# A change to a kernel

A Trainium2 kernel in Tile for eight cores. Each change is traced through the code before it is run; then its result is given, and at the end why.

## The inputs

From the reference program:

~~~python
kernel_name = 'mk_conv_attn_hybrid_d2_conv_nhwc384_r4_f24f1f'
~~~

The reference program's inputs, by name, type and shape, before any split over the cores:

~~~text
x: bfloat16 [32, 16, 16, 96]
L0_conv_w_qkv: bfloat16 [96, 288]
L0_conv_b_qkv: bfloat16 [288]
L0_conv_w_proj: bfloat16 [96, 96]
L0_conv_b_proj: bfloat16 [96]
L1_attn_qkv_w: bfloat16 [96, 288]
L1_attn_qkv_b: bfloat16 [288]
L1_attn_proj_w: bfloat16 [96, 96]
L1_attn_proj_b: bfloat16 [96]
L1_attn_lambda_k1: bfloat16 [12, 8]
L1_attn_lambda_v1: bfloat16 [12, 8]
L1_attn_lambda_k2: bfloat16 [12, 8]
L1_attn_lambda_v2: bfloat16 [12, 8]
L1_ffn_gate_w: bfloat16 [96, 4]
L1_ffn_gate_b: bfloat16 [4]
L1_ffn_w1: bfloat16 [4, 96, 384]
L1_ffn_b1: bfloat16 [4, 384]
L1_ffn_w2: bfloat16 [4, 384, 96]
L1_ffn_b2: bfloat16 [4, 96]
~~~

## The kernel

This version passes the check below.

~~~python
import math
from contextlib import ExitStack
import numpy as np
import ml_dtypes
import concourse.bass as bass
import concourse.tile as tile
from concourse import mybir
from concourse.libnrt import ArmIdentity
from concourse.kernels.custom_comms.operand import get_peer_info
F32 = mybir.dt.float32
BF16 = mybir.dt.bfloat16
I32 = mybir.dt.int32
AF = mybir.ActivationFunctionType
OP = mybir.AluOpType
AX = mybir.AxisListType
PSUM = bass.MemoryType.PSUM
C = 96
NH = 12
HD = 8
NE = 4
HID = 384
SCALE = HD ** -0.5
LAMBDA_INIT = 0.8 - 0.6 * math.exp(-0.3 * (2 - 1))
_PA = {ArmIdentity(k, n=128).logical: ArmIdentity(k, n=128).pa for k in range(128)}
NCH = 2
T = 512
WARM = (0, 0, 0)
LIMIT = 1e30
ONE2 = 1.0019378662109375
def input_shard_spec():
    return {"x": (("core_a", "core_b", "hbm"), None, None, None)}
def _consts():
    f = np.zeros((128, 96 * 3 + 4 + 24), np.float32)
    i = np.arange(96)
    same = (i[:, None] // HD) == (i[None, :] // HD)
    d = (i[:, None] % HD).astype(np.float64) - (i[None, :] % HD)
    f[:96, 0:96] = np.where(same, np.exp(-(d ** 2) / (2 * 0.5 ** 2)), 0.0)
    f[:96, 96:192] = same
    f[:96, 192:288] = np.where((i[:, None] // 3) == (i[None, :] // 3), -1.0 / 768.0, 0.0)
    for hh in range(4):
        f[:96, 288 + hh] = ((i // HD) % 4) == hh
    f[:24, 292:316] = -np.eye(24)
    b = np.zeros((128, 128 * 3 + 2), np.float32)
    b[:, 0:128] = np.eye(128)
    for im in range(2):
        for w in range(2):
            for r in range(8):
                for u in range(2):
                    for hh in range(2):
                        p = ((im * 16 + w * 8 + r) * 2 + u) * 2 + hh
                        q = ((im * 2 + w) * 2 + u) * 16 + r * 2 + hh
                        b[p, 128 + q] = 1.0
    for w in range(2):
        for j in range(4):
            for rh in range(16):
                b[w * 64 + j * 16 + rh, 256 + j * 32 + w * 16 + rh] = 1.0
    b[0:64, 384] = 1.0
    b[64:128, 385] = 1.0
    return f, b.astype(ml_dtypes.bfloat16)
def kernel(tc, ins, outs):
    nc = tc.nc
    out = outs[0]
    fc_np, bc_np = _consts()
    fc_d = nc.inline_tensor(fc_np, name="fconst")
    bc_d = nc.inline_tensor(bc_np, name="bconst")
    with ExitStack() as es:
        cst = es.enter_context(tc.tile_pool(name="cst", bufs=1))
        wk = es.enter_context(tc.tile_pool(name="wk", bufs=1))
        x_tm = [wk.tile([128, 4, C], BF16, name=f"x_tm{c}") for c in range(NCH)]
        xv = ins["x"].rearrange("(c i) h (w j) d -> c (i h w) (j d)", c=NCH, j=4)
        nc.sync.dma_start(out=x_tm[0][:].rearrange("p j c -> p (j c)"), in_=xv[0])
        nc.scalar.dma_start(out=x_tm[1][:].rearrange("p j c -> p (j c)"), in_=xv[1])
        bc = cst.tile([128, 386], BF16, name="bc")
        nc.sync.dma_start(out=bc[:], in_=bc_d[:, :])
        ident, permx, permo, ind = bc[:, 0:128], bc[:, 128:256], bc[:, 256:384], bc[:, 384:386]
        fc = cst.tile([128, 316], F32, name="fc")
        nc.scalar.dma_start(out=fc[:], in_=fc_d[:, :])
        gmask, bones, ggrp = fc[0:96, 0:96], fc[0:96, 96:192], fc[0:96, 192:288]
        hmask, selm = fc[0:96, 288:292], fc[0:24, 292:316]
        nc.scalar.preload_act_table_set("natural_log_exp_and_others")
        wq0 = cst.tile([96, 288], BF16, name="wq0")
        nc.sync.dma_start(out=wq0[:], in_=ins["L0_conv_w_qkv"][:, :])
        ws = [cst.tile([97, 2, 288], BF16, name=f"ws{c}") for c in range(NCH)]
        for c in range(NCH):
            nc.gpsimd.dma_start(out=ws[c][96:97], in_=ins["L0_conv_b_qkv"][None, None, :].broadcast_to([1, 2, 288]))
        wp0 = cst.tile([97, 96], BF16, name="wp0")
        nc.sync.dma_start(out=wp0[0:96, :], in_=ins["L0_conv_w_proj"][:, :])
        nc.sync.dma_start(out=wp0[96:97, :], in_=ins["L0_conv_b_proj"][None, :])
        lqkv = cst.tile([97, 288], BF16, name="lqkv")
        nc.sync.dma_start(out=lqkv[0:96, :], in_=ins["L1_attn_qkv_w"][:, :])
        nc.sync.dma_start(out=lqkv[96:97, :], in_=ins["L1_attn_qkv_b"][None, :])
        lam = cst.tile([96, 4], BF16, name="lam")
        wp1 = cst.tile([96, 96], BF16, name="wp1")
        t1 = [cst.tile([97, 2, 96], BF16, name=f"t1{c}") for c in range(NCH)]
        gw = cst.tile([97, NE], BF16, name="gw")
        w1 = cst.tile([97, NE, HID], BF16, name="w1")
        w2 = cst.tile([128, NE * 3, C], BF16, name="w2")
        b2blk = cst.tile([16, 4, C], BF16, name="b2blk")
        eps = cst.tile([128, 1], F32, name="eps")
        ones = cst.tile([128, 64], BF16, name="ones")
        vflat = [wk.tile([128, 4 * NH * 18], BF16, name=f"vbd{c}") for c in range(NCH)]
        vbd = [t[:].rearrange("p (g h u e) -> p g h u e", g=4, h=NH, u=2) for t in vflat]
        xn = [wk.tile([97, T], BF16, name=f"xn{c}") for c in range(NCH)]
        oT = [wk.tile([97, 4, 128], BF16, name=f"oT{c}") for c in range(NCH)]
        xaT = [wk.tile([97, 4, 128], BF16, name=f"xaT{c}") for c in range(NCH)]
        xfT = [wk.tile([97, 4, 128], BF16, name=f"xfT{c}") for c in range(NCH)]
        qa = [wk.tile([97, 4, 128], BF16, name=f"qa{c}") for c in range(NCH)]
        nc.vector.memset(eps[:], 1e-5)
        mhalf = cst.tile([128, 4], F32, name="mhalf")
        nc.vector.memset(mhalf[:], -0.5)
        ebase = cst.tile([128, 4, NE], F32, name="ebase")
        nc.vector.memset(ebase[:], math.e)
        wtile = cst.tile([128, 256], BF16, name="wtile")
        nc.vector.memset(wtile[:].bitcast(F32), ONE2)
        def one_row(eng, t):
            eng.memset(t.bitcast(F32), ONE2)
        one_row(nc.vector, ones[:])
        for c in range(NCH):
            one_row(nc.vector, xn[c][96:97, :])
        for c in range(NCH):
            nc.vector.memset(vflat[c][:].bitcast(F32), 0.0)
            for u in range(2):
                nc.vector.memset(vbd[c][u * 64:(u + 1) * 64, :, :, u, 8:9], 1.0)
        for t in (oT[0], xaT[0], oT[1], xaT[1], qa[0], qa[1], xfT[0], xfT[1]):
            one_row(nc.gpsimd, t[96:97].rearrange("p j t -> p (j t)"))
        for k, nme in enumerate(("k1", "v1", "k2", "v2")):
            nc.sync.dma_start(out=lam[:, k:k + 1], in_=ins["L1_attn_lambda_" + nme].rearrange("h (d o) -> (h d) o", o=1))
        nc.sync.dma_start(out=wp1[:], in_=ins["L1_attn_proj_w"][:, :])
        for c in range(NCH):
            nc.gpsimd.dma_start(out=t1[c][96:97], in_=ins["L1_attn_proj_b"][None, None, :].broadcast_to([1, 2, 96]))
        nc.sync.dma_start(out=gw[0:96, :], in_=ins["L1_ffn_gate_w"][:, :])
        nc.sync.dma_start(out=gw[96:97, :], in_=ins["L1_ffn_gate_b"][None, :])
        nc.sync.dma_start(out=w1[0:96, :, :], in_=ins["L1_ffn_w1"].rearrange("e d h -> d e h"))
        nc.gpsimd.dma_start(out=w1[96:97, :, :], in_=ins["L1_ffn_b1"][None, :, :])
        nc.gpsimd.dma_start(out=w2[:], in_=ins["L1_ffn_w2"].rearrange("e h d -> (e h) d").rearrange("(n p) d -> p n d", p=128))
        nc.gpsimd.memset(b2blk[:], 0.0)
        for j in range(4):
            nc.gpsimd.dma_start(out=b2blk[j * 4:(j + 1) * 4, j, :], in_=ins["L1_ffn_b2"][:, :])
        gm = cst.tile([96, 96], F32, name="gm")
        rcs = wk.tile([128, 4, NH, 2], F32, name="rcs")
        x2s = [wk.tile([128, 4, C], F32, name=f"x2_{c}") for c in range(NCH)]
        qT = [wk.tile([96, T], BF16, name=f"qT{c}") for c in range(NCH)]
        kT = [wk.tile([96, T], BF16, name=f"kT{c}") for c in range(NCH)]
        qx = [wk.tile([96, 4, T], BF16, name=f"qx{c}") for c in range(NCH)]
        sc = [wk.tile([128, 4, NE], F32, name=f"sc{c}") for c in range(NCH)]
        vare = wk.tile([128, 4], F32, name="vare")
        ge = [wk.tile([128, 4, NE], F32, name=f"ge{c}") for c in range(NCH)]
        gates = [wk.tile([128, 4, NE], F32, name=f"gt{c}") for c in range(NCH)]
        def setup(mm):
            lprod = cst.tile([96, 2], F32, name="lprod")
            nc.gpsimd.tensor_tensor(out=lprod[:], in0=lam[:, 0:4:2], in1=lam[:, 1:4:2], op=OP.mult)
            ps = mm()
            nc.tensor.matmul(ps[0:96, 0:2], lhsT=bones, rhs=lprod[:], start=True, stop=True)
            lexp = cst.tile([96, 2], F32, name="lexp")
            nc.scalar.activation(lexp[:], ps[0:96, 0:2], AF.Exp)
            lsc = cst.tile([96, 1], F32, name="lsc")
            nc.gpsimd.tensor_tensor(out=lsc[:], in0=lexp[:, 0:1], in1=lexp[:, 1:2], op=OP.subtract)
            nc.gpsimd.tensor_scalar(out=lsc[:], in0=lsc[:], scalar1=-SCALE, scalar2=SCALE * (1.0 - LAMBDA_INIT), op0=OP.mult, op1=OP.add)
            nc.gpsimd.tensor_scalar(out=gm[:], in0=gmask, scalar1=lsc[:, 0:1], scalar2=None, op0=OP.mult)
        def layernorm(src, c, nm, xT, mm, sl, late=False):
            st = wk.tile([128, 4, 6], F32, name=f"{nm}st{c}{sl}")
            mv = wk.tile([128, 4, 2], F32, name=f"{nm}mv{c}{sl}")
            for j in range(4):
                nc.vector.bn_stats(st[:, j, :], src[j])
            for j in range(4):
                nc.vector.bn_aggr(mv[:, j, :], st[:, j, :])
            rs = wk.tile([128, 4], F32, name=f"{nm}rs{c}{sl}")
            if late:
                nc.vector.tensor_scalar(out=vare[:], in0=mv[:, :, 1], scalar1=1e-5, scalar2=None, op0=OP.add)
                nc.gpsimd.tensor_tensor(out=rs[:], in0=vare[:], in1=mhalf[:], op=OP.pow)
            else:
                yield
                nc.scalar.activation(rs[:], mv[:, :, 1], AF.Ln, bias=eps[:, 0:1])
                nc.scalar.activation(rs[:], rs[:], AF.Exp, scale=-0.5)
            yield
            if not late:
                nb = wk.tile([128, 2], F32, name=f"{nm}nb{c}{sl}")
                nc.vector.scalar_tensor_tensor(out=nb[:], in0=mv[:, 2:4, 0], scalar=-1.0, in1=rs[:, 2:4], op0=OP.mult, op1=OP.mult)
            xh = [wk.tile([128, C], BF16, name=f"{nm}xh{c}{j}{sl}") for j in range(4)]
            pt = [mm(BF16) for _ in range(2)]
            for j in ((0, 1, 2, 3) if late else (0, 2, 1, 3)):
                if j < 2 or late:
                    nc.vector.tensor_scalar(out=xh[j][:], in0=src[j], scalar1=mv[:, j, 0:1], scalar2=rs[:, j:j + 1],
                                            op0=OP.subtract, op1=OP.mult)
                else:
                    nc.scalar.activation(xh[j][:], src[j], AF.Identity, bias=nb[:, j - 2:j - 1], scale=rs[:, j:j + 1])
            for j in range(4):
                nc.tensor.transpose(pt[j // 2][0:96, (j % 2) * 128:(j % 2 + 1) * 128], xh[j][:], ident)
            yield
            for half in range(2):
                o_ = xT[0:96, half * 2:half * 2 + 2, :].rearrange("p j t -> p (j t)")
                if half == 0 or late:
                    nc.vector.tensor_copy(out=o_, in_=pt[half][0:96, 0:256])
                else:
                    nc.scalar.copy(out=o_, in_=pt[half][0:96, 0:256])
            yield
        def prep(c, mm):
            x = x_tm[c]
            xsq = wk.tile([128, 4, C], BF16, name=f"xsq{c}")
            nc.scalar.activation(xsq[:, 0:2], x[:, 0:2], AF.Square)
            nc.vector.tensor_tensor(out=xsq[:, 2:4], in0=x[:, 2:4], in1=x[:, 2:4], op=OP.mult)
            pst = mm()
            for j in range(4):
                nc.tensor.matmul(pst[0:96, 0:2], lhsT=x[:, j, :], rhs=ind, start=(j == 0), stop=(j == 3))
            for j in range(4):
                nc.tensor.matmul(pst[0:96, 2:4], lhsT=xsq[:, j, :], rhs=ind, start=(j == 0), stop=(j == 3))
            sst = wk.tile([96, 4], F32, name=f"sst{c}")
            nc.vector.tensor_copy(out=sst[:], in_=pst[0:96, 0:4])
            yield
            pg = pst[0:96, 8:12]
            nc.tensor.matmul(pg, lhsT=ggrp, rhs=sst[:], start=True, stop=True)
            pt = mm(BF16)
            for j in range(4):
                nc.tensor.transpose(pt[0:96, j * 128:(j + 1) * 128], x[:, j, :], permx)
            gg = wk.tile([96, 4], F32, name=f"gg{c}")
            nc.vector.tensor_copy(out=gg[:], in_=pg)
            gv = wk.tile([96, 2], F32, name=f"gv{c}")
            for i in range(2):
                nc.vector.scalar_tensor_tensor(out=gv[:, i:i + 1], in0=gg[:, i:i + 1], scalar=gg[:, i:i + 1], in1=gg[:, 2 + i:3 + i], op0=OP.mult, op1=OP.add)
            nc.vector.tensor_scalar(out=gv[:], in0=gv[:], scalar1=0.0, scalar2=-1e-5, op0=OP.min, op1=OP.add)
            yield
            grs = wk.tile([96, 2], F32, name=f"grs{c}")
            ptv = pt[0:96, 0:512].rearrange("q (j i v h) -> q i v j h", j=4, i=2, v=4)
            xo = [xn[c][0:96, i * 256:(i + 1) * 256].rearrange("q (v j h) -> q v j h", v=4, j=4) for i in range(2)]
            nc.scalar.activation(xo[0], ptv[:, 0], AF.Identity, bias=gg[:, 0:1])
            nc.scalar.activation(grs[:], gv[:], AF.Ln, scale=-1.0)
            nc.scalar.activation(grs[:], grs[:], AF.Exp, scale=-0.5)
            nc.scalar.activation(xo[1], ptv[:, 1], AF.Identity, bias=gg[:, 1:2])
            yield
            pq, pk = [], []
            for i in range(2):
                nc.vector.tensor_scalar(out=ws[c][0:96, i, :], in0=wq0[:], scalar1=grs[:, i:i + 1], scalar2=None, op0=OP.mult)
            for i in range(2):
                xi = xn[c][:, i * 256:(i + 1) * 256]
                pq.append(mm())
                nc.tensor.matmul(pq[i][0:96, 0:256], lhsT=ws[c][:, i, 0:96], rhs=xi, start=True, stop=True)
                pk.append(mm())
                nc.tensor.matmul(pk[i][0:96, 0:256], lhsT=ws[c][:, i, 96:192], rhs=xi, start=True, stop=True)
            pv = mm()
            for i in range(2):
                for w in range(2):
                    nc.tensor.matmul(pv[:, (i * 2 + w) * 96:(i * 2 + w + 1) * 96], lhsT=xn[c][:, i * 256 + w * 128:i * 256 + (w + 1) * 128],
                                     rhs=ws[c][:, i, 192:288], start=True, stop=True)
            yield
            for i in range(2):
                cols = slice(i * 256, (i + 1) * 256)
                nc.scalar.activation(qT[c][:, cols], pq[i][0:96, 0:256], AF.Copy, scale=SCALE)
                nc.scalar.copy(out=kT[c][:, cols], in_=pk[i][0:96, 0:256])
                for hh in range(4):
                    eng = nc.gpsimd if hh == 3 else nc.vector
                    eng.tensor_scalar(out=qx[c][:, hh, cols], in0=qT[c][:, cols], scalar1=hmask[:, hh:hh + 1], scalar2=None, op0=OP.mult)
                yield
            for u in range(2):
                o_ = vbd[c][u * 64:(u + 1) * 64, :, :, u, 0:8]
                i_ = pv[u * 64:(u + 1) * 64, 0:384].rearrange("p (g h d) -> p g h d", g=4, h=NH)
                nc.vector.tensor_copy(out=o_, in_=i_)
            yield
        def win(i, fn):
            for w in range(2):
                for u in range(2):
                    fn(u, w, i * 256 + (w * 2 + u) * 64)
        def rowmax(c, i, mm):
            kx = wk.tile([96, 4, 256], BF16, name=f"kx{c}{i}")
            for hh in range(4):
                nc.vector.tensor_scalar(out=kx[:, hh, :], in0=kT[c][:, i * 256:(i + 1) * 256], scalar1=hmask[:, hh:hh + 1], scalar2=None, op0=OP.mult)
            mrow = wk.tile([24, 24, 128], BF16, name=f"mrow{c}{i}")
            mx = wk.tile([128, 3, 8], BF16, name=f"mx{c}{i}")
            for g in range(3):
                s = mm()
                win(i, lambda u, w, t0: nc.tensor.matmul(
                    s[u * 64:(u + 1) * 64, w * 256:(w + 1) * 256], lhsT=qT[c][g * 32:(g + 1) * 32, t0:t0 + 64],
                    rhs=kx[g * 32:(g + 1) * 32, :, t0 - i * 256:t0 - i * 256 + 64], start=True, stop=True))
                nc.vector.tensor_reduce(mx[:, g, :], s[:].rearrange("p (h s) -> p h s", s=64), axis=AX.X, op=OP.max)
            pm = mm(BF16)
            nc.tensor.transpose(pm[0:24, 0:128], mx[:].rearrange("p g h -> p (g h)"), ident)
            mT = wk.tile([24, 128], BF16, name=f"mT{c}{i}")
            nc.vector.tensor_copy(out=mT[:], in_=pm[0:24, 0:128])
            for k in range(24):
                nc.vector.tensor_scalar(out=mrow[:, k, :], in0=mT[:], scalar1=selm[:, k:k + 1], scalar2=None, op0=OP.mult)
            return mrow
        def scores(c, i, mm, sl=""):
            mrow = rowmax(c, i, mm) if sl else None
            p = wk.tile([128, 3, 2, 4, 64], BF16, name=f"p{c}{i}{sl}")
            for g in range(3):
                s = mm()
                win(i, lambda u, w, t0: nc.tensor.matmul(
                    s[u * 64:(u + 1) * 64, w * 256:(w + 1) * 256], lhsT=kT[c][g * 32:(g + 1) * 32, t0:t0 + 64],
                    rhs=qx[c][g * 32:(g + 1) * 32, :, t0:t0 + 64], start=True, stop=not sl))
                if sl:
                    for u in range(2):
                        nc.tensor.matmul(s[u * 64:(u + 1) * 64, :], lhsT=ones[0:24, 0:64],
                                         rhs=mrow[:, g * 8:(g + 1) * 8, u * 64:(u + 1) * 64], start=False, stop=True)
                nc.scalar.activation(p[:, g].rearrange("p w h t -> p (w h t)"), s[:], AF.Exp)
            return p
        def values(c, i, p, mm, sl=""):
            po = mm()
            for h in range(NH):
                for w in range(2):
                    nc.tensor.matmul(po[w * 64:(w + 1) * 64, h * 18:h * 18 + 18], lhsT=p[:, h // 4, w, h % 4, :],
                                     rhs=vbd[c][:, i * 2 + w, h, :, :], start=True, stop=True)
            pov = po[:, 0:216].rearrange("p (h u e) -> p h u e", u=2, e=9)
            rc = rcs[:, c * 2 + i]
            nc.vector.reciprocal(rc, pov[:, :, :, 8])
            o = [wk.tile([128, C], BF16, name=f"o{c}{i}{u}{sl}") for u in range(2)]
            for u in range(2):
                nc.vector.tensor_tensor(out=o[u][:].rearrange("p (h d) -> p h d", d=8), in0=pov[:, :, u, 0:8],
                                        in1=rc[:, :, u:u + 1].broadcast_to([128, NH, 8]), op=OP.mult)
            yield
            pt = mm(BF16)
            for u in range(2):
                nc.tensor.transpose(pt[0:96, u * 128:(u + 1) * 128], o[u][:], permo)
            o_ = oT[c][0:96, :, i * 64:(i + 1) * 64].rearrange("q j (r u h) -> q j r u h", u=2, h=2)
            i_ = pt[0:96, 0:256].rearrange("q (u j r h) -> q j r u h", u=2, j=4, h=2)
            nc.vector.tensor_copy(out=o_, in_=i_)
            yield
        def proj(c, out_j, stop):
            x = x_tm[c]
            for ps, js in out_j:
                nc.tensor.matmul(ps[:, 0:len(js) * 96], lhsT=ident, rhs=x[:, js[0]:js[-1] + 1, :].rearrange("p j c -> p (j c)"), start=True, stop=False)
                for k, j in enumerate(js):
                    nc.tensor.matmul(ps[:, k * 96:(k + 1) * 96], lhsT=oT[c][:, j, :], rhs=wp0[:], start=False, stop=stop and j == js[-1])
        fk = [wk.tile([128, 4, 192], BF16, name=f"fk{c}") for c in range(NCH)]
        def tail_a(c, mm, sl=""):
            px = [mm(), mm()]
            proj(c, [(px[0], (0, 1)), (px[1], (2, 3))], True)
            xT = xaT[c]
            yield from layernorm([px[j // 2][:, (j % 2) * 96:(j % 2 + 1) * 96] for j in range(4)], c, "a", xT, mm, sl)
            pkv = [mm() for _ in range(2)]
            ex = [wk.tile([128, 384], BF16, name=f"ex{c}{half}{sl}") for half in range(2)]
            for half in range(2):
                for jj in range(2):
                    nc.tensor.matmul(pkv[half][:, jj * 192:(jj + 1) * 192], lhsT=xT[:, half * 2 + jj, :], rhs=lqkv[:, 96:288], start=True, stop=True)
                nc.scalar.activation(ex[half][:], pkv[half][:, 0:384], AF.Exp)
            pq = mm()
            nc.tensor.matmul(pq[0:96, :], lhsT=lqkv[:, 0:96], rhs=xT[:].rearrange("p j t -> p (j t)"), start=True, stop=True)
            yield
            nc.scalar.copy(out=qa[c][0:96].rearrange("p j t -> p (j t)"), in_=pq[0:96, :])
            for half in range(2):
                nc.vector.tensor_scalar(out=ex[half][:], in0=ex[half][:], scalar1=1.0, scalar2=None, op0=OP.min)
                nc.vector.scalar_tensor_tensor(out=fk[c][:, half * 2:half * 2 + 2, :].rearrange("p j n -> p (j n)"), in0=pkv[half][:, 0:384],
                                               scalar=0.0, in1=ex[half][:], op0=OP.max, op1=OP.add)
            yield
        def tail_b(c, mm, sl="", late=False):
            px = [mm()] if late else [mm(), mm()]
            split = [(px[0], (0, 1, 2, 3))] if late else [(px[0], (0, 1)), (px[1], (2, 3))]
            src = [b[:, k * 96:(k + 1) * 96] for b, js in split for k in range(len(js))]
            proj(c, split, False)
            ag = wk.tile([96, 2, 96], BF16, name=f"ag{c}{sl}")
            for i in range(2):
                pa = mm()
                for j in range(4):
                    nc.tensor.matmul(pa[0:96, 0:96], lhsT=fk[c][i * 64:(i + 1) * 64, j, 96:192], rhs=fk[c][i * 64:(i + 1) * 64, j, 0:96],
                                     start=(j == 0), stop=(j == 3))
                nc.vector.tensor_tensor(out=ag[:, i, :], in0=pa[0:96, 0:96], in1=gm[:], op=OP.mult)
            yield
            pt1 = mm()
            for i in range(2):
                nc.tensor.matmul(pt1[0:96, i * 96:(i + 1) * 96], lhsT=ag[:, i, :], rhs=wp1[:], start=True, stop=True)
            t1o = t1[c][0:96].rearrange("p i n -> p (i n)")
            if late:
                nc.vector.tensor_copy(out=t1o, in_=pt1[0:96, 0:192])
            else:
                nc.scalar.copy(out=t1o, in_=pt1[0:96, 0:192])
            yield
            for b, js in split:
                for j in js:
                    for i in range(2):
                        nc.tensor.matmul(src[j][i * 64:(i + 1) * 64, :], lhsT=qa[c][:, j, i * 64:(i + 1) * 64],
                                         rhs=t1[c][:, i, :], start=False, stop=(j == js[-1]))
            yield from layernorm(src, c, "f", xfT[c], mm, sl, late)
            for b, js in split:
                x2h = x2s[c][:, js[0]:js[-1] + 1, :].rearrange("p j c -> p (j c)")
                if late:
                    nc.vector.tensor_copy(out=x2h, in_=b[:, 0:len(js) * 96])
                else:
                    nc.scalar.copy(out=x2h, in_=b[:, 0:len(js) * 96])
            pgt = mm()
            for j in range(4):
                nc.tensor.matmul(pgt[:, j * 4:(j + 1) * 4], lhsT=xfT[c][:, j, :], rhs=gw[:], start=True, stop=True)
            pg_ = pgt[:, 0:16].rearrange("p (j e) -> p j e", e=NE)
            mx = wk.tile([128, 4, 1], F32, name=f"mxg{c}{sl}")
            nc.vector.tensor_reduce(mx[:], pg_, axis=AX.X, op=OP.max)
            nc.vector.tensor_tensor(out=sc[c][:], in0=pg_, in1=mx[:].broadcast_to([128, 4, NE]), op=OP.subtract)
            nc.gpsimd.tensor_tensor(out=ge[c][:], in0=ebase[:], in1=sc[c][:], op=OP.pow)
            yield
        def gate(c, ytile):
            s_, g_ = sc[c], ge[c]
            rank = wk.tile([128, 4, 4], F32, name=f"rank{c}")
            cmp = wk.tile([128, 4, 4, 4], F32, name=f"cmp{c}")
            nc.gpsimd.memset(cmp[:], 0.0)
            for e in range(NE):
                if e > 0:
                    nc.vector.tensor_tensor(out=cmp[:, :, e, 0:e], in0=s_[:, :, 0:e], in1=s_[:, :, e:e + 1].broadcast_to([128, 4, e]), op=OP.is_ge)
                if e < NE - 1:
                    nc.vector.tensor_tensor(out=cmp[:, :, e, e + 1:4], in0=s_[:, :, e + 1:4], in1=s_[:, :, e:e + 1].broadcast_to([128, 4, 3 - e]), op=OP.is_gt)
            nc.vector.tensor_reduce(rank[:], cmp[:], axis=AX.X, op=OP.add)
            gk = wk.tile([128, 4, 4], F32, name=f"gk{c}")
            nc.vector.scalar_tensor_tensor(out=gk[:], in0=rank[:], scalar=2.0, in1=g_[:], op0=OP.is_lt, op1=OP.mult)
            zs = wk.tile([128, 4, 2], F32, name=f"zs{c}")
            nc.vector.tensor_reduce(zs[:, :, 0:1], g_[:], axis=AX.X, op=OP.add)
            nc.vector.tensor_reduce(zs[:, :, 1:2], gk[:], axis=AX.X, op=OP.add)
            den = wk.tile([128, 4, 1], F32, name=f"den{c}")
            nc.vector.scalar_tensor_tensor(out=den[:, :, 0], in0=zs[:, :, 0], scalar=1e-9, in1=zs[:, :, 1], op0=OP.mult, op1=OP.add)
            nc.vector.reciprocal(den[:], den[:])
            nc.vector.tensor_tensor(out=gates[c][:], in0=gk[:], in1=den[:].broadcast_to([128, 4, 4]), op=OP.mult)
            gb = wk.tile([128, 16], BF16, name=f"gb{c}")
            nc.gpsimd.tensor_copy(out=gb[:], in_=gates[c][:].rearrange("p j e -> p (j e)"))
            pgT = ytile(BF16)
            nc.tensor.transpose(pgT[0:16, 0:128], gb[:], ident)
            gT = wk.tile([16, 128], BF16, name=f"gT{c}")
            nc.vector.tensor_copy(out=gT[:], in_=pgT[0:16, 0:128])
            pgb = ytile(F32)
            nc.tensor.matmul(pgb[:, 0:384], lhsT=gT[:], rhs=b2blk[:].rearrange("p j c -> p (j c)"), start=True, stop=True)
            x2 = x2s[c][:].rearrange("p j c -> p (j c)")
            nc.vector.tensor_tensor(out=x2, in0=pgb[:, 0:384], in1=x2, op=OP.add)
        ORDERED = {mybir.EngineType.PE, mybir.EngineType.Activation, mybir.EngineType.DVE}
        def step(*gens):
            for g in gens:
                next(g, None)
        def drain(g):
            for _ in g:
                pass
        recv = wk.tile([128, 8, NCH, 384], BF16, name="recv")
        mine = [wk.tile([128, 4, C], BF16, name=f"mine{c}") for c in range(NCH)]
        with ExitStack() as st:
            p1 = st.enter_context(tc.tile_pool(name="p1", bufs=4, space=PSUM, reuse_waits="tile"))
            early = st.enter_context(ExitStack())
            p2 = early.enter_context(tc.tile_pool(name="p2", bufs=3, space=PSUM, reuse_waits="tile"))
            wp = early.enter_context(tc.tile_pool(name="wp", bufs=1, space=PSUM))
            wps = wp.tile([128, 512], F32, name="wps")
            turn = [0]
            def m1(dt=F32):
                return p1.tile([128, 512 if dt == F32 else 1024], dt, name="m1")
            def mm(dt=F32):
                turn[0] += 1
                return m1(dt) if turn[0] % 2 else p2.tile([128, 512 if dt == F32 else 1024], dt, name="m2")
            def warm(n):
                for _ in range(n):
                    nc.tensor.matmul(wps[:], lhsT=ident, rhs=bc[:, 0:256].rearrange("p (o n) -> p o n", o=1).broadcast_to([128, 2, 256]), start=True, stop=True)
            A, B = prep(0, mm), prep(1, mm)
            P, V = {}, {}
            drain(A)
            for i in range(2):
                P[i] = scores(0, i, mm)
                drain(values(0, i, P[i], mm))
            drain(tail_a(0, mm))
            drain(B)
            for i in range(2):
                P[i] = scores(1, i, mm)
                drain(values(1, i, P[i], mm))
            setup(mm)
            good = wk.tile([128, 2, 96], BF16, name="good")
            rf = rcs[:].rearrange("p k h u -> p (k h u)")
            nc.gpsimd.tensor_scalar(out=good[:, 0, :], in0=rf, scalar1=LIMIT, scalar2=None, op0=OP.is_le)
            nc.gpsimd.tensor_scalar(out=good[:, 1, :], in0=rf, scalar1=1.0 / LIMIT, scalar2=None, op0=OP.is_ge)
            pb = mm()
            nc.tensor.matmul(pb[0:1, 0:192], lhsT=ones[:, 0:1], rhs=good[:].rearrange("p n k -> p (n k)"), start=True, stop=True)
            flag = wk.tile([1, 1], I32, name="flag")
            with nc.allow_low_precision("a flag"):
                nc.vector.tensor_reduce(flag[:], pb[0:1, 0:192], axis=AX.X, op=OP.min)
            rv = nc.values_load(flag[0:1, 0:1], min_val=0, max_val=128, skip_runtime_bounds_check_because="a count of partitions")
            drain(tail_b(0, mm))
            drain(tail_a(1, mm))
            with tc.If(rv < 128, preferred_fallthrough_block=False):
                for c in range(NCH):
                    for i in range(2):
                        drain(values(c, i, scores(c, i, mm, "s"), mm, "s"))
                drain(tail_a(0, mm, "s"))
                drain(tail_b(0, mm, "s"))
                drain(tail_a(1, mm, "s"))
            early.close()
            st.enter_context(tc.manual_schedule(engines=ORDERED))
            big = st.enter_context(tc.tile_pool(name="big", bufs=2, space=PSUM, reuse_waits="tile"))
            hs = {}
            acc = {c: x2s[c] for c in range(NCH)}
            def hidden(c, q, e):
                hp = big.tile([128, 4, 256], F32, name="big")
                for k in range(3):
                    nc.tensor.matmul(hp[:, k, :], lhsT=w1[:, e, k * 128:(k + 1) * 128], rhs=xfT[c][:, q * 2:q * 2 + 2, :].rearrange("p j t -> p (j t)"),
                                     start=True, stop=True)
                h = hs[c, q, e] = wk.tile([128, 3, 256], BF16, tag="h", bufs=5, name="h")
                nc.scalar.activation(h[:], hp[:, 0:3, :], AF.Gelu)
            def combine(c, q, e):
                h, py = hs[c, q, e], m1()
                x2 = x2s[c][:, q * 2:q * 2 + 2, :]
                dst = mine[c][:, q * 2:q * 2 + 2, :] if e == NE - 1 else x2
                for j in range(2):
                    for k in range(3):
                        nc.tensor.matmul(py[:, j * 96:(j + 1) * 96], lhsT=h[:, k, j * 128:(j + 1) * 128], rhs=w2[:, e * 3 + k, :],
                                         start=(k == 0), stop=(k == 2))
                g = gates[c][:, q * 2:q * 2 + 2, e:e + 1]
                if c == 0:
                    yg = wk.tile([128, 2, C], F32, tag="yg", bufs=3, name="yg")
                    nc.vector.tensor_tensor(out=yg[:], in0=py[:, 0:192].rearrange("p (j d) -> p j d", j=2), in1=g.broadcast_to([128, 2, C]), op=OP.mult)
                    nc.gpsimd.tensor_tensor(out=dst, in0=x2, in1=yg[:], op=OP.add)
                else:
                    for j in range(2):
                        nc.vector.scalar_tensor_tensor(out=dst[:, j], in0=py[:, j * 96:(j + 1) * 96], scalar=g[:, j],
                                                       in1=x2[:, j], op0=OP.mult, op1=OP.add)
            order = [(c, q, e) for c in range(NCH) for q in range(2) for e in range(NE)]
            B2 = tail_b(1, m1, late=True)
            LAG = 3
            for k in range(len(order) + LAG):
                if k < len(order):
                    hidden(*order[k])
                if k == 0:
                    step(B2)
                    gate(0, m1)
                if 1 <= k < 8:
                    step(B2)
                if k == 8:
                    gate(1, m1)
                if k >= LAG:
                    combine(*order[k - LAG])
        ov = out.rearrange("(r c i) h (w j) d -> c (i h w) r (j d)", r=8, c=NCH, j=4)
        pieces = [(0, slice(0, 384)), (1, slice(0, 192)), (1, slice(192, 384))]
        with tc.collective(replica_groups=[list(range(8))], shared_outs=[recv[:]], sems=len(pieces)) as cc:
            for arm in tc.SwitchCoreId([mybir.EngineType.Pool, mybir.EngineType.SP], n=128):
                rank = arm.logical % 8
                root = arm.logical - rank
                if rank == 0:
                    cc.wait_entry_barrier(synchronizes=[recv[:]])
                    for k, (c, cols) in enumerate(pieces):
                        cc.wait_inc(cc.sems[k], sum(_inc(root + r, root) for r in range(1, 8)), acquire=[recv[:, 1:8, c, cols]])
                        nc.sync.dma_start(out=ov[c, :, 0, cols], in_=mine[c][:].rearrange("p j c -> p (j c)")[:, cols])
                        nc.sync.dma_start(out=ov[c, :, 1:8, cols], in_=recv[:, 1:8, c, cols])
                else:
                    peer = get_peer_info(_PA[arm.logical], _PA[root])
                    for k, (c, cols) in enumerate(pieces):
                        cc.remote_dma(recv[:, rank, c, cols], mine[c][:].rearrange("p j c -> p (j c)")[:, cols], remote_sem=cc.sems[k],
                                      pid=peer.peer_pid, routing_id=peer.peer_routing_id, dma_engine_mask=peer.peer_dma_mask)
def _inc(src, dst):
    return bin(get_peer_info(_PA[src], _PA[dst]).peer_dma_mask).count("1")
~~~

## The check

Each version is built for the chip and then run in the instruction-level simulator with its race detector on. The run must end, and the outputs must be finite and agree with the reference within bounds. A version can fail by a data race, a semaphore race, a deadlock, NaN or inf, wrong values, a read of memory that it has not written, or a refusal by the build. The simulator fills memory that was never written with NaN and refuses most reads of bytes that still belong to an earlier tile. Tile gives a tile its slot at its first write; tiles of one tag take their slots in the order in which the code first writes them, while other ready work may be reordered; a deadlock over slots is found when the kernel is built.

## Change 1, to the kernel above

~~~diff
--- before.py
+++ after.py
@@ -24,9 +24,224 @@
 _PA = {ArmIdentity(k, n=128).logical: ArmIdentity(k, n=128).pa for k in range(128)}
 NCH = 2
 T = 512
-WARM = (0, 0, 0)
+GREED = 0.004
+TRIES = 30
+LOG = True
 LIMIT = 1e30
 ONE2 = 1.0019378662109375
+class Lazy:
+    def __init__(self, root=None, ops=(), alloc=None, pool=None):
+        self.root, self.ops, self.alloc, self.pool, self.real = root or self, ops, alloc, pool, None
+    def __getitem__(self, k):
+        return Lazy(self.root, self.ops + (("__getitem__", (k,), {}),))
+    def rearrange(self, *a, **k):
+        return Lazy(self.root, self.ops + (("rearrange", a, k),))
+    def broadcast_to(self, *a):
+        return Lazy(self.root, self.ops + (("broadcast_to", a, {}),))
+    def resolve(self):
+        r = self.root
+        if r.real is None:
+            r.real = r.alloc()
+        v = r.real
+        for name, a, k in self.ops:
+            v = getattr(v, name)(*a, **k)
+        return v
+class Op:
+    pass
+ENG_LAT = {"tensor": 200, "scalar": 170, "vector": 130, "gpsimd": 160}
+def _size(ap):
+    n = 1
+    for d in ap.shape[1:]:
+        n *= d
+    return n
+def _mask(ap):
+    dims = list(ap.ap)
+    row = dims[0][0]
+    offs = [ap.offset % row]
+    for st, n in dims[1:-1]:
+        offs = [o + st * i for o in offs for i in range(n)] if st else offs
+    st, n = dims[-1] if len(dims) > 1 else (1, 1)
+    m = 0
+    for o in offs:
+        if st in (0, 1):
+            m |= ((1 << (n if st else 1)) - 1) << o
+        else:
+            for i in range(n):
+                m |= 1 << (o + st * i)
+    p0 = ap.offset // row
+    return p0, p0 + dims[0][1], m
+def _cost(eng, name, out, ins, kw, views):
+    big = [_size(v) for v in views] or [1]
+    if eng == "tensor":
+        rhs = kw.get("rhs")
+        if name == "transpose":
+            return 128 * 0.5 + 8
+        n = _size(rhs)
+        return n * 0.5 * (4 if rhs.dtype == F32 else 1) + 8
+    n = _size(out) if not isinstance(out, Lazy) else max(big)
+    psum = any(isinstance(v, Lazy) for v in ins)
+    if eng == "scalar":
+        return n * 0.833 + 52 + 60 * (hasattr(kw.get("scale"), "ap") + hasattr(kw.get("bias"), "ap"))
+    if eng == "gpsimd":
+        return 350 + 160 * n if kw.get("op") == OP.pow else 200 + 1.2 * n
+    if name == "bn_stats":
+        return 165
+    if name == "bn_aggr":
+        return 75
+    if name == "reciprocal":
+        return 60 + 6.5 * n
+    if name == "tensor_reduce":
+        return 85 if not isinstance(ins[0], Lazy) else 150
+    if name == "scalar_tensor_tensor":
+        return 70 + 1.04 * n + (60 if hasattr(kw.get("scalar"), "ap") and n > 8 else 0)
+    if psum or out.dtype == F32:
+        return 65 + 1.04 * n + (120 if kw.get("scalar2") is not None and n > 8 else 0) - (0.54 * n if name == "tensor_copy" and n == 256 else 0)
+    return 65 + 0.52 * n
+class Recorder:
+    def __init__(self, nc):
+        self.nc, self.ops, self.on = nc, [], False
+        for e in ("tensor", "vector", "scalar", "gpsimd"):
+            setattr(self, e, EngineProxy(self, e))
+    def __getattr__(self, k):
+        return getattr(self.nc, k)
+    def add(self, eng, name, a, kw, prio=0):
+        op = Op()
+        op.eng, op.name, op.a, op.kw, op.prio = eng, name, a, kw, prio
+        outs_, ins_ = [], []
+        for i, v in enumerate(a):
+            if isinstance(v, Lazy) or hasattr(v, "ap"):
+                (outs_ if i == 0 else ins_).append(v)
+        for k, v in kw.items():
+            if isinstance(v, Lazy) or hasattr(v, "ap"):
+                (outs_ if k == "out" else ins_).append(v)
+        views = [v for v in outs_ + ins_ if not isinstance(v, Lazy)]
+        op.dur = _cost(eng, name, outs_[0], ins_, kw, views) if outs_ else 1283
+        op.w = [(v.root, None) if isinstance(v, Lazy) else (v.name, _mask(v)) for v in outs_]
+        op.r = [(v.root, None) if isinstance(v, Lazy) else (v.name, _mask(v)) for v in ins_]
+        op.tiles = [t for t, m in op.w + op.r if m is None]
+        if eng == "tensor" and name == "matmul" and not kw.get("start"):
+            op.acc = True
+        self.ops.append(op)
+        return op
+    def deps(self):
+        hist = {}
+        for i, op in enumerate(self.ops):
+            op.i, op.pre = i, set()
+            for acc, isw in [(x, False) for x in op.r] + [(x, True) for x in op.w]:
+                t, m = acc
+                for j, m2, w2 in hist.get(t, ()):
+                    if j == i or not (isw or w2):
+                        continue
+                    if m is None:
+                        op.pre.add(j)
+                    elif m[0] < m2[1] and m2[0] < m[1] and m[2] & m2[2]:
+                        op.pre.add(j)
+            for acc, isw in [(x, False) for x in op.r] + [(x, True) for x in op.w]:
+                hist.setdefault(acc[0], []).append((i, acc[1], isw))
+            op.succ = []
+        for op in self.ops:
+            for j in op.pre:
+                self.ops[j].succ.append(op.i)
+    def schedule(self, avail, ready, caps, rng=None, noise=0.0):
+        ops = self.ops
+        n = len(ops)
+        pri = [0.0] * n
+        for op in reversed(ops):
+            best = op.prio
+            for s in op.succ:
+                lat = 0 if op.eng == ops[s].eng == "tensor" else ENG_LAT[op.eng]
+                best = max(best, pri[s] + lat)
+            pri[op.i] = best + op.dur
+        if rng is not None:
+            key = [p + noise * rng.standard_normal() for p in pri]
+        else:
+            key = pri
+        left = [len(op.pre) for op in ops]
+        uses = {}
+        for op in ops:
+            for t in set(op.tiles):
+                uses.setdefault(t, [0, 0.0])[0] += 1
+        free = {k: [(0.0, j) for j in range(v)] for k, v in caps.items()}
+        slot = {}
+        live = set()
+        eng_t = dict(avail)
+        at = [0.0] * n
+        for op in ops:
+            at[op.i] = max([ready.get(t, 0.0) for t, m in op.r if m is not None] or [0.0])
+        cand = [op.i for op in ops if left[op.i] == 0]
+        order = []
+        start = [0.0] * n
+        while cand:
+            best = None
+            for i in cand:
+                op = ops[i]
+                t = max(at[i], eng_t[op.eng])
+                ok = True
+                for x in op.tiles:
+                    if x not in live:
+                        f = free[x.pool]
+                        if not f:
+                            ok = False
+                        else:
+                            t = max(t, min(f)[0])
+                if not ok:
+                    continue
+                k = (t - GREED * key[i], -key[i])
+                if best is None or k < best[0]:
+                    best = (k, i, t)
+            if best is None:
+                return None
+            _, i, t = best
+            op = ops[i]
+            cand.remove(i)
+            start[i] = t
+            end = t + op.dur
+            eng_t[op.eng] = end
+            for x in set(op.tiles):
+                if x not in live:
+                    live.add(x)
+                    f = free[x.pool]
+                    slot[x] = min(f)
+                    f.remove(slot[x])
+                u = uses[x]
+                u[0] -= 1
+                u[1] = max(u[1], end)
+                if u[0] == 0:
+                    free[x.pool].append((u[1] + 150, slot[x][1]))
+            order.append(i)
+            for s in op.succ:
+                so = ops[s]
+                lat = 0 if op.eng == so.eng == "tensor" else ENG_LAT[op.eng]
+                at[s] = max(at[s], end + lat)
+                left[s] -= 1
+                if left[s] == 0:
+                    cand.append(s)
+        if len(order) < n:
+            return None
+        self.slots = None
+        score = max(start[i] + ops[i].dur + ops[i].prio for i in range(n))
+        return score, sorted(range(n), key=lambda i: (start[i], i)), start, eng_t, {x: v[1] for x, v in slot.items()}
+    def best(self, avail, ready, caps, tries, seed=1):
+        self.deps()
+        res = self.schedule(avail, ready, caps)
+        rng = np.random.default_rng(seed)
+        for k in range(tries):
+            r = self.schedule(avail, ready, caps, rng, 200.0 * (1 + k % 8))
+            if r is not None and (res is None or r[0] < res[0]):
+                res = r
+        return res
+    def emit(self, i):
+        op = self.ops[i]
+        real = lambda v: v.resolve() if isinstance(v, Lazy) else v
+        getattr(getattr(self.nc, op.eng), op.name)(*[real(v) for v in op.a], **{k: real(v) for k, v in op.kw.items()})
+class EngineProxy:
+    def __init__(self, rec, eng):
+        self.rec, self.eng = rec, eng
+    def __getattr__(self, name):
+        real = getattr(getattr(self.rec.nc, self.eng), name)
+        if not self.rec.on or name in ("dma_start",):
+            return real
+        return lambda *a, **kw: self.rec.add(self.eng, name, a, kw)
 def input_shard_spec():
     return {"x": (("core_a", "core_b", "hbm"), None, None, None)}
 def _consts():
@@ -58,7 +273,7 @@
     b[64:128, 385] = 1.0
     return f, b.astype(ml_dtypes.bfloat16)
 def kernel(tc, ins, outs):
-    nc = tc.nc
+    nc = Recorder(tc.nc)
     out = outs[0]
     fc_np, bc_np = _consts()
     fc_d = nc.inline_tensor(fc_np, name="fconst")
@@ -413,7 +628,7 @@
             nc.tensor.matmul(pgb[:, 0:384], lhsT=gT[:], rhs=b2blk[:].rearrange("p j c -> p (j c)"), start=True, stop=True)
             x2 = x2s[c][:].rearrange("p j c -> p (j c)")
             nc.vector.tensor_tensor(out=x2, in0=pgb[:, 0:384], in1=x2, op=OP.add)
-        ORDERED = {mybir.EngineType.PE, mybir.EngineType.Activation, mybir.EngineType.DVE}
+        ORDERED = {mybir.EngineType.PE, mybir.EngineType.Activation, mybir.EngineType.DVE, mybir.EngineType.Pool}
         def step(*gens):
             for g in gens:
                 next(g, None)
@@ -423,32 +638,51 @@
         recv = wk.tile([128, 8, NCH, 384], BF16, name="recv")
         mine = [wk.tile([128, 4, C], BF16, name=f"mine{c}") for c in range(NCH)]
         with ExitStack() as st:
+            st.enter_context(tc.manual_schedule(engines=ORDERED))
             p1 = st.enter_context(tc.tile_pool(name="p1", bufs=4, space=PSUM, reuse_waits="tile"))
             early = st.enter_context(ExitStack())
             p2 = early.enter_context(tc.tile_pool(name="p2", bufs=3, space=PSUM, reuse_waits="tile"))
             wp = early.enter_context(tc.tile_pool(name="wp", bufs=1, space=PSUM))
             wps = wp.tile([128, 512], F32, name="wps")
-            turn = [0]
-            def m1(dt=F32):
-                return p1.tile([128, 512 if dt == F32 else 1024], dt, name="m1")
-            def mm(dt=F32):
-                turn[0] += 1
-                return m1(dt) if turn[0] % 2 else p2.tile([128, 512 if dt == F32 else 1024], dt, name="m2")
+            def bank(pool):
+                return pool.tile([128, 512], F32, name="bank")
+            def lazy(kind, alloc):
+                def get(dt=F32):
+                    def real():
+                        t = alloc(z.slot)
+                        return t[:] if dt == F32 else t[:].bitcast(BF16)
+                    z = Lazy(alloc=real, pool=kind)
+                    return z
+                return get
             def warm(n):
                 for _ in range(n):
-                    nc.tensor.matmul(wps[:], lhsT=ident, rhs=bc[:, 0:256].rearrange("p (o n) -> p o n", o=1).broadcast_to([128, 2, 256]), start=True, stop=True)
-            A, B = prep(0, mm), prep(1, mm)
-            P, V = {}, {}
-            drain(A)
-            for i in range(2):
-                P[i] = scores(0, i, mm)
-                drain(values(0, i, P[i], mm))
-            drain(tail_a(0, mm))
-            drain(B)
-            for i in range(2):
-                P[i] = scores(1, i, mm)
-                drain(values(1, i, P[i], mm))
+                    tc.nc.tensor.matmul(wps[:, 0:256], lhsT=ident, rhs=bc[:, 0:256], start=True, stop=True)
+            def run(sched, hooks=(), heat=True):
+                score, order, start, eng_t, slots = sched
+                for x, j in slots.items():
+                    x.slot = j
+                hooks = sorted(hooks, key=lambda x: x[0])
+                pe = None
+                for i in order:
+                    while hooks and start[i] >= hooks[0][0]:
+                        hooks.pop(0)[1]()
+                    op = nc.ops[i]
+                    if op.eng == "tensor":
+                        if heat and pe is not None and start[i] - pe > 250:
+                            warm(min(int((start[i] - pe - 100) / 130), 12))
+                        pe = start[i] + op.dur
+                    nc.emit(i)
+                for h in hooks:
+                    h[1]()
+                nc.ops = []
+            nc.on = True
+            mm = lazy("m", lambda k: bank(p1 if k < 4 else p2))
+            drain(prep(0, mm))
+            drain(prep(1, mm))
             setup(mm)
+            for c in range(NCH):
+                for i in range(2):
+                    drain(values(c, i, scores(c, i, mm), mm))
             good = wk.tile([128, 2, 96], BF16, name="good")
             rf = rcs[:].rearrange("p k h u -> p (k h u)")
             nc.gpsimd.tensor_scalar(out=good[:, 0, :], in0=rf, scalar1=LIMIT, scalar2=None, op0=OP.is_le)
@@ -456,11 +690,42 @@
             pb = mm()
             nc.tensor.matmul(pb[0:1, 0:192], lhsT=ones[:, 0:1], rhs=good[:].rearrange("p n k -> p (n k)"), start=True, stop=True)
             flag = wk.tile([1, 1], I32, name="flag")
-            with nc.allow_low_precision("a flag"):
-                nc.vector.tensor_reduce(flag[:], pb[0:1, 0:192], axis=AX.X, op=OP.min)
-            rv = nc.values_load(flag[0:1, 0:1], min_val=0, max_val=128, skip_runtime_bounds_check_because="a count of partitions")
+            fop = nc.vector.tensor_reduce(flag[:], pb[0:1, 0:192], axis=AX.X, op=OP.min)
+            fop.prio = 5000
+            drain(tail_a(0, mm))
             drain(tail_b(0, mm))
+            n0 = len(nc.ops)
             drain(tail_a(1, mm))
+            for op in nc.ops:
+                if op.w and op.w[0][0] == xfT[0].name:
+                    op.prio = 11000
+                if op.w and op.w[0][0] in ("ex10_set",):
+                    op.prio = 12400
+            for op in nc.ops[n0:]:
+                if op.name == "activation" and op.kw.get("out") is None and op.a[2] == AF.Exp and op.dur > 200:
+                    op.prio = 12400
+                if op.w and op.w[0][0] == fk[1].name:
+                    op.prio = 9500
+            ready = {x_tm[0].name: 2800.0, x_tm[1].name: 3200.0, wq0.name: 3000.0, lqkv.name: 4000.0, wp1.name: 6500.0, lam.name: 6500.0, gw.name: 7000.0}
+            sched = nc.best({"tensor": 2800.0, "scalar": 2800.0, "vector": 2100.0, "gpsimd": 5500.0}, ready, {"m": 7}, TRIES)
+            if LOG:
+                print("SCHED region 1", sched[0], sched[3])
+                for i in sched[1]:
+                    op = nc.ops[i]
+                    w = op.w[0][0] if op.w else ""
+                    print("OPS %8.0f %6.0f %-7s %-18s %s" % (sched[2][i], op.dur, op.eng, op.name, w if isinstance(w, str) else "ps%d" % sched[4][w]))
+            box = {}
+            def load():
+                box["rv"] = tc.nc.values_load(flag[0:1, 0:1], min_val=0, max_val=128, skip_runtime_bounds_check_because="a count of partitions")
+            with tc.nc.allow_low_precision("a flag"):
+                run(sched, [(max(sched[3].values()) - 2500, load)])
+            rv = box["rv"]
+            nc.on = False
+            turn = [0]
+            def mm(dt=F32):
+                turn[0] += 1
+                t = bank((p1, p2)[turn[0] % 2])[:]
+                return t if dt == F32 else t.bitcast(BF16)
             with tc.If(rv < 128, preferred_fallthrough_block=False):
                 for c in range(NCH):
                     for i in range(2):
@@ -469,16 +734,17 @@
                 drain(tail_b(0, mm, "s"))
                 drain(tail_a(1, mm, "s"))
             early.close()
-            st.enter_context(tc.manual_schedule(engines=ORDERED))
             big = st.enter_context(tc.tile_pool(name="big", bufs=2, space=PSUM, reuse_waits="tile"))
             hs = {}
-            acc = {c: x2s[c] for c in range(NCH)}
+            nc.on = True
+            m1 = lazy("m", lambda k: bank(p1))
+            mbig = lazy("big", lambda k: big.tile([128, 4, 256], F32, name="big"))
             def hidden(c, q, e):
-                hp = big.tile([128, 4, 256], F32, name="big")
+                hp = mbig()
                 for k in range(3):
                     nc.tensor.matmul(hp[:, k, :], lhsT=w1[:, e, k * 128:(k + 1) * 128], rhs=xfT[c][:, q * 2:q * 2 + 2, :].rearrange("p j t -> p (j t)"),
                                      start=True, stop=True)
-                h = hs[c, q, e] = wk.tile([128, 3, 256], BF16, tag="h", bufs=5, name="h")
+                h = hs[c, q, e] = wk.tile([128, 3, 256], BF16, name=f"h{c}{q}{e}")
                 nc.scalar.activation(h[:], hp[:, 0:3, :], AF.Gelu)
             def combine(c, q, e):
                 h, py = hs[c, q, e], m1()
@@ -490,28 +756,29 @@
                                          start=(k == 0), stop=(k == 2))
                 g = gates[c][:, q * 2:q * 2 + 2, e:e + 1]
                 if c == 0:
-                    yg = wk.tile([128, 2, C], F32, tag="yg", bufs=3, name="yg")
+                    yg = wk.tile([128, 2, C], F32, name=f"yg{q}{e}")
                     nc.vector.tensor_tensor(out=yg[:], in0=py[:, 0:192].rearrange("p (j d) -> p j d", j=2), in1=g.broadcast_to([128, 2, C]), op=OP.mult)
                     nc.gpsimd.tensor_tensor(out=dst, in0=x2, in1=yg[:], op=OP.add)
                 else:
                     for j in range(2):
                         nc.vector.scalar_tensor_tensor(out=dst[:, j], in0=py[:, j * 96:(j + 1) * 96], scalar=g[:, j],
                                                        in1=x2[:, j], op0=OP.mult, op1=OP.add)
-            order = [(c, q, e) for c in range(NCH) for q in range(2) for e in range(NE)]
-            B2 = tail_b(1, m1, late=True)
-            LAG = 3
-            for k in range(len(order) + LAG):
-                if k < len(order):
-                    hidden(*order[k])
-                if k == 0:
-                    step(B2)
-                    gate(0, m1)
-                if 1 <= k < 8:
-                    step(B2)
-                if k == 8:
-                    gate(1, m1)
-                if k >= LAG:
-                    combine(*order[k - LAG])
+            gate(0, m1)
+            drain(tail_b(1, m1, late=True))
+            gate(1, m1)
+            for c in range(NCH):
+                for q in range(2):
+                    for e in range(NE):
+                        hidden(c, q, e)
+                    for e in range(NE):
+                        combine(c, q, e)
+            t0 = sched[3]
+            sched = nc.best({"tensor": t0["tensor"] + 1500, "scalar": t0["scalar"] + 1700, "vector": t0["vector"] + 400, "gpsimd": t0["gpsimd"] + 400},
+                            {}, {"m": 4, "big": 2}, TRIES)
+            if LOG:
+                print("SCHED region 2", sched[0], sched[3])
+            run(sched, heat=False)
+            nc.on = False
         ov = out.rearrange("(r c i) h (w j) d -> c (i h w) r (j d)", r=8, c=NCH, j=4)
         pieces = [(0, slice(0, 384)), (1, slice(0, 192)), (1, slice(192, 384))]
         with tc.collective(replica_groups=[list(range(8))], shared_outs=[recv[:]], sems=len(pieces)) as cc:
~~~

### Trace

1. The diff, in order.
- The constants become `GREED`, `TRIES` and `LOG`. `Lazy`, `Op`, `_mask`, `_cost`, `Recorder` and `EngineProxy` are added: a recorder with its own list scheduler.
- `nc = Recorder(tc.nc)`.
- `ORDERED` gains Pool, and `manual_schedule` opens before the pools.
- PSUM tiles become F32 banks with tag "bank" in p1 (4) and p2 (3). BF16 use goes through `bitcast`. `warm` now writes `wps[:, 0:256]`.
- Region 1 is recorded, scheduled with `{"m": 7}` and emitted. `values_load` becomes a hook.
- The If body uses a direct `mm`.
- Region 2 is recorded with `{"m": 4, "big": 2}`. The `h` and `yg` tiles get unique names, and the LAG loop goes.

2. Are operands and space legal? A [128,512] F32 tile is 2048 bytes, and its BF16 view has 1024 elements: one bank. 4+3+1 is 8 banks. After `early.close()`, p1's 4 and big's 2×2 make 8. The h tiles go from 5×1536 to 16×1536 bytes and yg from 3×768 to 8×768, about 20 KiB more; growth is small against 208 KiB. The warm operands are `ident` and `bc`, both loaded, and `wps` has no reader.

3. Does the recorder lose an order? `deps` records read-write and write-write pairs per name and mask. A Lazy tile has mask None, so any write to it orders against every earlier access. All matmuls of one bank therefore stay in source order, and accumulation flags keep their sequence. Emission sorts on `(start[i], i)`, and a successor starts no earlier than its predecessor's end. Semaphores still come from Tile. No race follows.

4. Can emission overfill p1? A slot returns through `free[x.pool].append((u[1] + 150, slot[x][1]))`, and the next holder starts no earlier. Sorted by start, every use of the old holder precedes the first write of the new one. At most 4 tiles with k<4 are live, and 3 others. This holds whenever a schedule exists.

5. Does a region 1 schedule exist? The first `proj` matmul reads only `ident` and `x_tm`, so the px tiles of tail_a(0), tail_b(0) and tail_a(1) are early candidates: 2+2+2 = 6 slots held, one left. pst, pq, pk, pv, s, pa and pt each finish without another new tile. po is different: its first matmul needs only `p[:, 0]`, while h=4 needs `p[:, 1]`, hence another s. When s for g=0 frees at exp end+150, s for g=1 has t = end+150 and po has t = end+170, and s has the higher priority. `GREED` times a noise of 200 is 0.8 ns, so s wins in quiet tries. Region 1 probably schedules.

6. Is the flag written before the load? The load is hooked at `max(sched[3].values()) - 2500`. The flag path after the last reciprocal is about 1.4 us, up to about 4.4 us behind a 2910 ns Pool pow. tail_a(1) after the same reciprocal is six microseconds or more. A thin but likely margin.

7. Region 2, first trip. `hidden(0,0,0)` takes a big slot for three matmuls of 136, then Gelu of 768×0.833+52 = 692. Nothing else holds big, so c=0 runs at about 725 per expert. A c=0 py is released by the `yg` multiply, which needs only `gates[0]`, not a slot. c=0 closes.

8. Region 2 for c=1. What releases py? Its reader is `scalar_tensor_tensor(... scalar=g[:, j], in1=x2[:, j] ...)`. That reads `x2s[1]`, last written in `gate(1, m1)` by `in0=pgb[:, 0:384], in1=x2`. gate(1) is recorded earlier, so it is a predecessor. pgb and pgT come from `m1`, the same four slots as py. The matmuls that first take py need only h and `w2`, neither gates nor x2. So four c=1 py tiles taken before pgT would hold every slot while waiting for pgb.

9. Which comes first? Measure from q=0 of `xfT[1]`.
- py: 130 + 408 + 200 to the first Gelu, 692 + 3×725 to the fourth's end, +170: about 3.8 us to the fourth py.
- pgT: the second half's copy and latency 0.32, pgt 0.24, reduce 0.28, subtract 0.21, then pow on gpsimd at `350 + 160 * n` with n=16, 2910+160, then gk, reduce, den, reciprocal and gates at about 0.2 each, and gb 0.38: about 5.6 us.

The fourth py comes about 1.8 us before pgT.

10. Could c=0 work delay the c=1 Gelus by 1.8 us? c=0 Gelus end near tensor start+6.4 us, plus some PE contention. The tail_b(1) chain up to `xfT[1]` is about 7 us from the same origin: 450+450 matmuls, the ag and t1 steps, bn_stats 660, bn_aggr 300, pow 990, four xh at 285, transposes and copies. DVE also serves gate(0) and yg, which delays it further. Little backlog remains. px is freed by the x2 copy, so it only adds a slot for py to take.

11. Does the scheduler hold back? `k = (t - GREED * key[i], -key[i])` picks chiefly by time; 0.004×1600 noise is about 6 ns against 1800. With `free["m"]` empty, pgT is `ok = False`, every c=1 combine is missing a predecessor, and the remaining py tiles are refused. `if best is None: return None`. All 31 tries meet the same margin. `best` returns None, and `sched[0]` raises a TypeError while the kernel is being built.

12. Other places. `manual_schedule` now encloses `tc.If`; the printed lines do not show whether that is accepted. The If body runs in source order, and its px, pa, pt and pgt counts fit 4+3.

13. Weighing. The slot cycle in region 2's own scheduler is the main fault; its timing is estimated with a margin of nearly 2 us. It would stop kernel construction before any simulation, by a builder error rather than a hang on the machine. The thin load margin of step 6 ranks behind it. The forecast is a failed build, with real doubt because start times were estimated by hand.

Verdict before the run: the build refuses it (chance of passing: 39 in 100).

### Result

The version passed the check.

## Why change 1 passed

A near version deadlocked:

~~~text
concourse.bass_interp.DeadlockException: Deadlock detected!
Tile bank_355 (needed by I-356, InstMatmult from kernel.py::232) is waiting for a slot of tag 'bank' (without tag= or offset=, a tile's tag is its name) of pool 'p1' (bufs=4); all of that tag's slots are held by bank_300, bank_314, bank_321, bank_334.
If the tiles on a line above must be live at the same time, raise bufs= for their tag or give some of them another tag.
Core 0, ins I-358, InstActivation from kernel.py::232 deadlocked waiting for instruction I-356, InstMatmult from kernel.py::232 to complete in instruction I-358
[cut]
~~~

From that version to this one (the hunks that bear on the fault; 6 others are left out):

~~~diff
--- before.py
+++ after.py
@@ -161,5 +162,6 @@
             for t in set(op.tiles):
                 uses.setdefault(t, [0, 0.0])[0] += 1
-        free = {k: [0.0] * v for k, v in caps.items()}
+        free = {k: [(0.0, j) for j in range(v)] for k, v in caps.items()}
+        slot = {}
         live = set()
         eng_t = dict(avail)
@@ -200,10 +202,11 @@
                     live.add(x)
                     f = free[x.pool]
-                    f.remove(min(f))
+                    slot[x] = min(f)
+                    f.remove(slot[x])
                 u = uses[x]
                 u[0] -= 1
                 u[1] = max(u[1], end)
                 if u[0] == 0:
-                    free[x.pool].append(u[1] + 150)
+                    free[x.pool].append((u[1] + 150, slot[x][1]))
             order.append(i)
             for s in op.succ:
@@ -216,6 +219,7 @@
         if len(order) < n:
             return None
+        self.slots = None
         score = max(start[i] + ops[i].dur + ops[i].prio for i in range(n))
-        return score, sorted(range(n), key=lambda i: (start[i], i)), start, eng_t
+        return score, sorted(range(n), key=lambda i: (start[i], i)), start, eng_t, {x: v[1] for x, v in slot.items()}
     def best(self, avail, ready, caps, tries, seed=1):
         self.deps()
@@ -646,13 +650,16 @@
                 def get(dt=F32):
                     def real():
-                        t = alloc()
+                        t = alloc(z.slot)
                         return t[:] if dt == F32 else t[:].bitcast(BF16)
-                    return Lazy(alloc=real, pool=kind)
+                    z = Lazy(alloc=real, pool=kind)
+                    return z
                 return get
             def warm(n):
                 for _ in range(n):
                     tc.nc.tensor.matmul(wps[:, 0:256], lhsT=ident, rhs=bc[:, 0:256], start=True, stop=True)
-            def run(sched, hooks=()):
-                score, order, start, eng_t = sched
+            def run(sched, hooks=(), heat=True):
+                score, order, start, eng_t, slots = sched
+                for x, j in slots.items():
+                    x.slot = j
                 hooks = sorted(hooks, key=lambda x: x[0])
                 pe = None
@@ -669,10 +676,6 @@
                     h[1]()
                 nc.ops = []
-            side = [0]
-            def either():
-                side[0] += 1
-                return bank((p1, p2)[0 if side[0] % 7 in (1, 3, 5, 0) else 1])
             nc.on = True
-            mm = lazy("m", either)
+            mm = lazy("m", lambda k: bank(p1 if k < 4 else p2))
             drain(prep(0, mm))
             drain(prep(1, mm))
~~~

The easiest place to break is PSUM slots. The recorder models seven interchangeable banks, `{"m": 7}`, while Tile has two pools, p1 with 4 and p2 with 3.

The near version chose the pool by a counter at allocation, `side[0] % 7 in (1, 3, 5, 0)`, regardless of which modelled bank had come free. Tiles do not die in allocation order, so the counter could ask p1 for a fifth live tile while the model's free bank lay in p2. The message shows the p1 side of this: bank_355 needs p1, and bank_300, bank_314, bank_321 and bank_334 hold all four slots. Its number points to region 1: the line is the recorder's emission, region 1 as printed here records 421 instructions before region 2 emits any, and the waiting one is I-356.

Here the model keeps identities: `free[x.pool].append((u[1] + 150, slot[x][1]))`, `x.slot = j`, `bank(p1 if k < 4 else p2)`. At most four live tiles have k below 4. Emission is sorted by `(start[i], i)`, so every use of a bank's old holder is emitted before its next holder's first write. Every wait, slot waits included, points backwards in that order, so no cycle forms.

The deciding rule comes from the message and the code: a tag with `bufs=4` in a pool must never need five live tiles. Had every try been incomplete, `best` would have returned None and stopped construction; the pass shows both regions found a complete schedule.

On a chip. No chip run of this version is shown, and a pass in the simulator leaves that open.

The trace in hindsight. Step 4 closed the real risk correctly. Step 5's list of tiles that finish without another new tile is too wide: `prep`'s pt is read with `bias=gg[:, 0:1]`, which comes from pst, and pa is read with `gm`, which comes from the ps tile of `setup`; the pass shows that neither blocked the schedule that was used. Steps 10 and 11 produced the false finding.

Step 11 said "All 31 tries meet the same margin", weighing the noise only against time gaps. When an engine is busy, many candidates share `t = max(at[i], eng_t[op.eng])`, so the noisy `key` decides among them and can reorder whole runs. `best` also needs only one complete schedule, because `res is None or r[0] < res[0]` accepts any later success.

Step 10's "Little backlog remains" was not summed. Tensor work ahead of c=1 is about 8 × 408 ns of hidden matmuls, 8 × 336 ns of combines and some 2 us of tail_b(1) and gate(0), near 8 us. DVE adds eight `yg` multiplies of about 265 ns besides gate(0). Such a load likely delays the c=1 Gelus or py tiles. Step 9's 3.8 and 5.6 us recount correctly, but assume engines free at once. Which try succeeded, and by what margin, is not shown.

To carry over. When a kernel plans its own PSUM use before emission, check that the planned bank decides the pool at allocation, and count live tiles per tag in each pool. Before claiming that a randomised scheduler always fails, check how ties are broken and whether one successful try is enough.
